# A change to a kernel

A Trainium2 kernel in raw Bass for eight cores. Each change is traced through the code before it is run; then its result is given, and at the end why.

## The inputs

From the reference program:

~~~python
kernel_name = 'mk_seq_preln_d1_jaxref_2048_7141a3'
~~~

The reference program's inputs, by name, type and shape, before any split over the cores:

~~~text
L0_attn_x: float32 [1, 16384, 2048]
L0_attn_W: float32 [2048, 2048]
L0_attn_lam_logit: float32 [4]
L0_attn_eta: float32 [4]
L0_attn_gamma: float32 [2048]
L0_attn_beta: float32 [2048]
L0_ffn_SU_ug: float32 [2048]
L0_ffn_SU_dp: float32 [8192]
L0_ffn_Wscale_ug: float32 [16384]
L0_ffn_Wscale_dp: float32 [2048]
L0_ffn_W_up: float32 [8192, 2048]
L0_ffn_W_gate: float32 [8192, 2048]
L0_ffn_W_down: float32 [2048, 8192]
~~~

## The kernel

This version passes the check below. Parts that the changes do not touch are left out, as marked.

~~~python
import numpy as np
import contextlib
import concourse.bass as bass
import concourse.mybir as mybir
from concourse.bass_utils import run_bass_kernel_spmd
F32 = mybir.dt.float32
BF16 = mybir.dt.bfloat16
AF = mybir.ActivationFunctionType
ALU = mybir.AluOpType
AX = mybir.AxisListType
NCORE = 8
T = 2048
D = 2048
J = 8192
TC = T // 128
# ... lines 16 to 21 stand in the diff
    nc = bass.Bass("TRN2", target_bir_lowering=False)
# ... lines 23 to 31 stand in the diff
    betain = nc.dram_tensor("betain", [1, D], F32, kind="ExternalInput")
    suugin = nc.dram_tensor("suugin", [1, D], F32, kind="ExternalInput")
    sudpin = nc.dram_tensor("sudpin", [64, 128], F32, kind="ExternalInput")
    wsupin = nc.dram_tensor("wsupin", [64, 128], F32, kind="ExternalInput")
    wsgin = nc.dram_tensor("wsgin", [64, 128], F32, kind="ExternalInput")
    wsdpin = nc.dram_tensor("wsdpin", [1, D], F32, kind="ExternalInput")
# ... lines 38 to 40 left out
    tmsin = nc.dram_tensor("tmsin", [128, 128], F32, kind="ExternalInput")
    mgein = nc.dram_tensor("mgein", [128, 128], F32, kind="ExternalInput")
    riotain = nc.dram_tensor("riotain", [128, 4], F32, kind="ExternalInput")
    grid4in = nc.dram_tensor("grid4in", [4, 128], F32, kind="ExternalInput")
    expoin = nc.dram_tensor("expoin", [128, PREV], F32, kind="ExternalInput")
# ... lines 46 to 55 stand in the diff
    def sb(stack, name, shape, dt=F32):
        return stack.enter_context(nc.sbuf_tensor(name, shape, dt))
    def ps(stack, name, shape, dt=F32):
        return stack.enter_context(nc.psum_tensor(name, shape, dt))
    s_const = sem("s_const")
# ... lines 61 to 78 stand in the diff
    pe_xt = sem("pe_xt")
    pe_bc = sem("pe_bc")
    pe_mrow = sem("pe_mrow")
    pe_z = sem("pe_z")
    pe_h = sem("pe_h")
# ... lines 84 to 91 stand in the diff
    dv_lam = sem("dv_lam")
    dv_scal = sem("dv_scal")
    dv_row = sem("dv_row")
# ... lines 95 to 100 left out
    dv_bc = sem("dv_bc")
# ... lines 102 to 104 left out
    dv_carry = sem("dv_carry")
    dv_x2 = sem("dv_x2")
# ... lines 107 to 113 stand in the diff
    ac_step = sem("ac_step")
    ac_sq = sem("ac_sq")
    ac_rs = sem("ac_rs")
    ac_w4 = sem("ac_w4")
    ac_xt = sem("ac_xt")
    ac_z = sem("ac_z")
# ... lines 120 to 126 stand in the diff
    tms_s = sb(top, "tms_s", [128, 128], F32)
    mge_s = sb(top, "mge_s", [128, 128], F32)
    riota_s = sb(top, "riota_s", [128, 4], F32)
    grid4_s = sb(top, "grid4_s", [4, 128], F32)
    consts = sb(top, "consts", [128, 8], F32)
# ... lines 132 to 137 left out
    bmf = sb(top, "bmf", [128, 128], F32)
    cscr = sb(top, "cscr", [128, 128], F32)
    clcoef = sb(top, "clcoef", [128, 4], BF16)
    aloc = sb(top, "aloc", [4, 128], BF16)
    amc = [sb(top, f"amc{i}", [4, 128], BF16) for i in range(2)]
# ... lines 143 to 204 stand in the diff
        pe.wait_ge(ac_lam, 3)
        pe.matmul(pstat[:, 0:4], onesr[0:1, :], srow[0:1, 4:8], start=True, stop=True)
        pe.matmul(pstat[:, 4:8], onesr[0:1, :], srow[0:1, 8:12], start=True, stop=True)
        for i in range(4):
            ins = pe.transpose(pstat[0:4, 8 + i:9 + i], srow[0:1, 4 * i:4 * i + 4],
                               i128f_s[0:1, 0:1])
        ins.then_inc(pe_scal, 1)
        pe.wait_ge(dv_scal, 3)
        for i in range(3):
            pe.wait_ge(s_row, 16 * (i + 1))
            if i:
                pe.wait_ge(dv_row, i)
            pe.transpose(pstat[:, 64 * i:64 * i + 64], rowload[0:64, :],
                         i128f_s[0:64, 0:64]).then_inc(pe_row, 1)
        for k in range(PREV):
            b = k % 2
            pe.wait_ge(dv_cast, k + 1)
            for c in range(DC):
                x0 = (3 + b) * D + c * 128
                ins = pe.matmul(pp2[:, 4 * c:4 * c + 4], wzT_s[:, x0:x0 + 128], w4b[b][:, :],
                                start=(k == 0 and c == 0), stop=(k == PREV - 1 and c == DC - 1))
            ins.then_inc(pe_pp, 1)
# ... lines 227 to 236 left out
        pe.wait_ge(s_rowb, 32)
        pe.wait_ge(dv_row, 3)
        for i, row in enumerate((gam_b, bet_b)):
            for s in range(4):
                if 4 * i + s:
                    pe.wait_ge(dv_bc, 4 * i + s)
                pe.matmul(pstat[:, 0:512], onesb[0:1, :], row[0:1, s * 512:(s + 1) * 512],
                          start=True, stop=True).then_inc(pe_bc, 1)
        pe.wait_ge(dv_bc, 8)
        pe.wait_ge(dv_pev, 1)
        pe.wait_ge(s_wz, 16 * DC)
        for s in range(4):
            if s:
                pe.wait_ge(dv_m, s)
            for c in range(DC):
                ins = pe.matmul(pstat[0:4, 0:512], pprev_bf[:, 4 * c:4 * c + 4],
                                wzT_s[:, c * D + s * 512:c * D + (s + 1) * 512],
                                start=(c == 0), stop=(c == DC - 1))
            ins.then_inc(pe_mrow, 1)
        pe.wait_ge(dv_m, 4)
        for j in range(TC):
            b = j % 2
            for hh in range(2):
                n = 2 * j + hh
                pe.wait_ge(ac_xt, (j + 1) * DC)
# ... lines 262 to 265 left out
                for c in range(DC):
                    for s in range(2):
                        e0 = c * D + hh * 1024 + s * 512
                        ins = pe.matmul(pz2[hh][:, s * 512:(s + 1) * 512],
# ... lines 270 to 272 left out
                ins.then_inc(pe_z, 1)
# ... lines 274 to 277 left out
                if n == 0:
                    pe.wait_ge(ac_xt, TC * DC)
                for s in range(2):
# ... lines 281 to 284 left out
                    ins = pe.matmul(ph2[hh][:, q], amc[b][:, :], marow[0:4, e],
                                    start=False, stop=True)
                ins.then_inc(pe_h, 1)
                for s in range(2):
                    e = slice(hh * 1024 + s * 512, hh * 1024 + (s + 1) * 512)
                    ins = pe.matmul(pz2[hh][0:4, s * 512:(s + 1) * 512], clcoef[:, :], zbf[:, e],
                                    start=True, stop=True)
                ins.then_inc(pe_cl, 1)
        pe.wait_ge(s_row, 64)
        pe.wait_ge(dv_hev, 2 * TC)
        pe.wait_ge(dv_carry, 2 * TC)
        for s in range(4):
            if s:
                pe.wait_ge(dv_bc, 8 + s)
            pe.matmul(pH[0][:, 0:512], onesr[0:1, :], su_b[0:1, s * 512:(s + 1) * 512],
                      start=True, stop=True).then_inc(pe_bc, 1)
        pe.wait_ge(dv_bc, 12)
        for j in range(TC):
            pe.wait_ge(dv_u, j + 1)
            for c in range(DC):
# ... lines 305 to 307 left out
                pe.transpose(ptB[c % 2][:, 0:128], HhB[j % 2][:, c * 128:(c + 1) * 128],
                             i128b_s[:, :]).then_inc(pe_ut, 1)
        pe.wait_ge(ac_ut, TC * DC)
        for n in range(4 * DC):
            if n >= 2:
                pe.wait_ge(ac_uh, n - 1)
            u0 = (n // 4) * T + (n % 4) * 512
# ... lines 315 to 370 stand in the diff
        def step(ins):
            steps[0] += 1
            ins.then_inc(dv_step, 1)
        def wait_step():
            dv.wait_ge(dv_step, steps[0])
# ... lines 376 to 391 left out
        dv.memset(onesb[:, :], 1.0).then_inc(dv_set, 1)
        dv.memset(carry[:, :], 0.0).then_inc(dv_set, 1)
        dv.memset(carry_bf[:, :], 0.0).then_inc(dv_set, 1)
# ... lines 395 to 399 left out
        dv.tensor_scalar_mul(srow[0:1, 12:16], srow[0:1, 4:8], 128.0).then_inc(dv_lam, 1)
        dv.wait_ge(pe_scal, 1)
# ... lines 402 to 411 stand in the diff
            wait_step()
            dv.tensor_scalar(cscr[:, :], tms_s[:, :], lnlam_b[:, k:k + 1], None,
                             ALU.mult).then_inc(dv_ex, 1)
            dv.wait_ge(ac_ex, k + 1)
            step(dv.tensor_scalar(cscr[:, :], cscr[:, :], eta_b[:, k:k + 1], None, ALU.mult))
# ... lines 417 to 429 left out
        dv.tensor_scalar(a4t[:, :], a4t[:, :], scol[0:4, 1:2], None, ALU.mult).then_inc(dv_ex, 1)
# ... lines 431 to 433 left out
        for k in range(PREV):
# ... lines 435 to 443 left out
            dv.tensor_scalar(w4f[:, :], lnlam_b[:, :], expo_s[:, k:k + 1], None,
                             ALU.mult).then_inc(dv_w4, 1)
# ... lines 446 to 467 left out
            if j >= 2:
                dv.wait_ge(pe_xt, (j - 1) * DC)
            else:
                dv.wait_ge(pe_pp, k)
            dv.tensor_scalar(Hh[g][:, :], G[g][:, :], statc[:, 1:2], statc[:, 4:5],
                             ALU.add, ALU.mult).then_inc(dv_xn, 1)
        dv.wait_ge(pe_pp, PREV)
        dv.tensor_copy(pprev_bf[:, :], pp2[:, 0:64]).then_inc(dv_pev, 1)
        for i, row in enumerate((gam_b, bet_b)):
            for s in range(4):
                dv.wait_ge(pe_bc, 4 * i + s + 1)
# ... lines 479 to 497 left out
        for j in range(TC):
            b, sp = j % 2, 8 * (j % 2)
            for hh in range(2):
# ... lines 501 to 503 left out
                if j >= 2:
                    dv.wait_ge(dv_x2, j - 1)
                dv.tensor_copy(hb2[b][:, half], ph2[hh][:, :]).then_inc(dv_hev, 1)
# ... lines 507 to 510 left out
                dv.tensor_copy(carry_bf[0:4, half], carry[0:4, half]).then_inc(dv_carry, 1)
# ... lines 512 to 526 left out
            dv.tensor_add(G[b][:, :], hb2[b][:, :], G[b][:, :]).then_inc(dv_x2, 1)
        su_scale = 1.0 / (SCALE * float(np.sqrt(D)))
        for s in range(4):
            dv.wait_ge(pe_bc, 8 + s + 1)
            dv.tensor_scalar_mul(su_b[:, s * 512:(s + 1) * 512], pH[0][:, 0:512],
                                 su_scale).then_inc(dv_bc, 1)
        dv.wait_ge(dv_bc, 12)
        for j in range(TC):
# ... lines 535 to 540 left out
            if j >= 2:
                dv.wait_ge(pe_ut, (j - 1) * DC)
# ... lines 543 to 549 left out
            for dist in (1, 2, 4, 8):
                q, g = dist * 128, DC // (2 * dist)
                vv = HhB[b][:, :].rearrange("p (g two q) -> p g two q", two=2, q=q)
# ... lines 553 to 555 left out
                step(dv.tensor_sub(vv[:, :, 1, :], vv[:, :, 0, :], vv[:, :, 1, :]))
                wait_step()
                if dist < 8:
                    step(dv.tensor_copy(vv[:, :, 0, :], t))
                    wait_step()
# ... lines 561 to 630 stand in the diff
        def rstd(sp):
            stats[0] += 1
# ... lines 633 to 637 left out
            ac.activation(statc[:, sp + 4:sp + 5], statc[:, sp + 4:sp + 5], AF.Exp,
                          scale=consts[:, 2:3]).then_inc(ac_rs, 1)
        ac.wait_ge(s_const, 16 * 11)
        ac.wait_ge(dv_set, 8)
        ac.activation(srow[0:1, 0:4], srow[0:1, 0:4], AF.Exp,
                      scale=consts[0:1, 3:4]).then_inc(ac_lam, 1)
# ... lines 644 to 654 left out
        for k in range(PREV):
# ... lines 656 to 679 left out
            for c in range(DC):
                ac.wait_ge(pe_xt, j * DC + c + 1)
# ... lines 682 to 686 left out
        for j in range(TC):
            b, sp = j % 2, 8 * (j % 2)
            for hh in range(2):
# ... lines 690 to 693 left out
                ac.copy(zbf[:, hh * 1024:(hh + 1) * 1024], pz2[hh][:, :]).then_inc(ac_z, 1)
# ... lines 695 to 699 left out
            if j >= 2:
                ac.wait_ge(dv_x2, j - 1)
# ... lines 702 to 704 left out
        for j in range(TC):
            b, sp = j % 2, 8 * (j % 2)
            ac.wait_ge(s_g[b], 16 * (16 + j // 2 + 1))
            ac.wait_ge(ac_sq, stats[0])
            if j < 2:
# ... lines 710 to 716 stand in the diff
                ac.wait_ge(pe_ut, j * DC + c + 1)
                ac.copy(uT_s[:, c * T + j * 128:c * T + (j + 1) * 128],
                        ptB[c % 2][:, 0:128]).then_inc(ac_ut, 1)
        for n in range(4 * DC):
# ... lines 721 to 738 stand in the diff
                         (grid4_s, grid4in), (expo_s, expoin), (pmask_s, pmaskin)):
            sy.dma_start(out=dst[:, :], in_=src[:, :]).then_inc(s_const, 16)
        sy.dma_start(out=srow[0:1, 0:4], in_=lamlog[:, :]).then_inc(s_const, 16)
        sy.dma_start(out=srow[0:1, 8:12], in_=etain[:, :]).then_inc(s_const, 16)
        sy.dma_start(out=rowload[:, :], in_=sudpin[:, :]).then_inc(s_row, 16)
        sy.wait_ge(dv_row, 1)
        sy.dma_start(out=rowload[:, :], in_=wsupin[:, :]).then_inc(s_row, 16)
        sy.wait_ge(pe_row, 2)
        sy.dma_start(out=rowload[:, :], in_=wsgin[:, :]).then_inc(s_row, 16)
        for j in range(TC):
            if j >= 2:
                sy.wait_ge(ac_xt, (j - 1) * DC)
            sy.dma_start(out=G[j % 2][:, :],
                         in_=xown[j * 128:(j + 1) * 128, :]).then_inc(s_g[j % 2], 16)
        for j in range(TC):
# ... lines 754 to 758 left out
            sy.dma_start(out=G[b][:, :], in_=xown[j * 128:(j + 1) * 128, :]).then_inc(s_g[b], 16)
            sy.wait_ge(dv_x2, j + 1)
            sy.dma_start(out=x2_dram[j * 128:(j + 1) * 128, :],
                         in_=G[b][:, :]).then_inc(s_x2st[b], 16)
        sy.wait_ge(pe_h, 2 * TC)
        sy.dma_start(out=su_b[0:1, :], in_=suugin[:, :]).then_inc(s_row, 16)
        for j in range(TC):
            b = j % 2
            sy.wait_ge(s_x2st[b], 16 * 8)
            if j >= 2:
# ... lines 769 to 835 stand in the diff
        for k in range(PREV):
            if k >= 3:
                gp.wait_ge(ac_w4, k - 2)
                gp.wait_ge(dv_cast, k - 2)
# ... lines 840 to 842 left out
            if k % 10 == 9 and c <= 15:
                gp.dma_start(out=wzT_s[:, c * D:(c + 1) * D],
                             in_=wzT[c * 128:(c + 1) * 128, :]).then_inc(s_wz, 16)
        gp.wait_ge(pe_pp, PREV)
        gp.wait_ge(ac_w4, PREV)
        gp.wait_ge(dv_cast, PREV)
# ... lines 849 to 878 stand in the diff
    blk.scalar(act_program)
    blk.sync(sp_program)
    blk.gpsimd(pool_program)
    top.close()
# ... lines 883 to 889 left out
def kernel(**inputs):
# ... lines 891 to 900 left out
    ws_dp = np.asarray(inputs["L0_ffn_Wscale_dp"]).reshape(1, D)
    W_up = np.asarray(inputs["L0_ffn_W_up"])
    W_gate = np.asarray(inputs["L0_ffn_W_gate"])
    W_down = np.asarray(inputs["L0_ffn_W_down"])
# ... lines 905 to 913 stand in the diff
    ti = np.arange(128, dtype=np.float32)
    tms = (ti[None, :] - ti[:, None]).astype(np.float32)
    mge = (ti[None, :] >= ti[:, None]).astype(np.float32)
# ... lines 917 to 923 stand in the diff
        "wsupin": np.ascontiguousarray(ws_ug[:J].reshape(64, 128)).astype(np.float32),
        "wsgin": np.ascontiguousarray(ws_ug[J:].reshape(64, 128)).astype(np.float32),
        "wsdpin": ws_dp.astype(np.float32),
# ... lines 927 to 931 left out
    for c in range(NCORE):
        tau = np.arange(128, dtype=np.float64)[:, None]
        jj = np.arange(PREV, dtype=np.float64)[None, :]
# ... lines 935 to 949 left out
~~~

## The check

Each version is built for the chip and then run in the instruction-level simulator with its race detector on. The run must end, and the outputs must be finite and agree with the reference within bounds. A version can fail by a data race, a semaphore race, a deadlock, NaN or inf, wrong values, a read of memory that it has not written, or a refusal by the build. The simulator fills memory that was never written with NaN and refuses most reads of bytes that still belong to an earlier tile.

## Change 1, to the kernel above

~~~diff
--- before.py
+++ after.py
@@ -16,6 +16,8 @@
 DC = D // 128
 JC = J // 128
 PREV = (NCORE - 1) * TC
+NB = D // 64
+NS = 4 * JC
 EPS = 1e-5
 SCALE = 64.0
 def build_nc():
@@ -23,9 +25,8 @@
     xfull = nc.dram_tensor("xfull", [PREV * 128, D], F32, kind="ExternalInput")
     xown = nc.dram_tensor("xown", [T, D], F32, kind="ExternalInput")
     wzT = nc.dram_tensor("wzT", [D, D], F32, kind="ExternalInput")
-    wupT = nc.dram_tensor("wupT", [D, J], F32, kind="ExternalInput")
-    wgateT = nc.dram_tensor("wgateT", [D, J], F32, kind="ExternalInput")
-    wdnT = nc.dram_tensor("wdnT", [J, D], F32, kind="ExternalInput")
+    wug = nc.dram_tensor("wug", [2 * JC, 128, DC * 128], F32, kind="ExternalInput")
+    wdn = nc.dram_tensor("wdn", [NB, 128, JC * 64], F32, kind="ExternalInput")
     lamlog = nc.dram_tensor("lamlog", [1, 4], F32, kind="ExternalInput")
     etain = nc.dram_tensor("etain", [1, 4], F32, kind="ExternalInput")
     gammain = nc.dram_tensor("gammain", [1, D], F32, kind="ExternalInput")
@@ -46,10 +47,8 @@
     pmaskin = nc.dram_tensor("pmaskin", [128, PREV], F32, kind="ExternalInput")
     yout = nc.dram_tensor("yout", [T, D], F32, kind="ExternalOutput")
     x2_dram = nc.dram_tensor("x2_dram", [T, D], F32, kind="Internal")
-    wup_bf = nc.dram_tensor("wup_bf", [D, J], BF16, kind="Internal")
-    wgate_bf = nc.dram_tensor("wgate_bf", [D, J], BF16, kind="Internal")
-    v_dram = nc.dram_tensor("v_dram", [J, T], BF16, kind="Internal")
-    v2_dram = nc.dram_tensor("v2_dram", [J, T], BF16, kind="Internal")
+    v_dram = nc.dram_tensor("v_dram", [4, 128, JC, 512], BF16, kind="Internal")
+    wdh_dram = nc.dram_tensor("wdh_dram", [NB, 128, JC, 64], BF16, kind="Internal")
     top = contextlib.ExitStack()
     def sem(name):
         return top.enter_context(nc.semaphore(name))
@@ -61,18 +60,18 @@
     s_row = sem("s_row")
     s_g = [sem("s_g0"), sem("s_g1")]
     s_x2st = [sem("s_x2st0"), sem("s_x2st1")]
-    s_slab = [sem("s_slab0"), sem("s_slab1")]
+    s_wst = [sem(f"s_wst{i}") for i in range(3)]
+    s_wdn = sem("s_wdn")
+    s_wdh = sem("s_wdh")
     s_vst = [sem("s_vst0"), sem("s_vst1")]
-    s_vq = [sem("s_vq0"), sem("s_vq1")]
-    s_v2st = [sem("s_v2st0"), sem("s_v2st1")]
-    s_v2sl = [sem("s_v2sl0"), sem("s_v2sl1")]
-    s_ep = [sem("s_ep0"), sem("s_ep1")]
-    s_y = [sem("s_y0"), sem("s_y1")]
+    s_vp = [sem(f"s_vp{i}") for i in range(8)]
+    s_wr = [sem(f"s_wr{i}") for i in range(8)]
+    s_wsd = sem("s_wsd")
+    s_x2 = [sem(f"s_x2{i}") for i in range(8)]
+    s_y = [sem(f"s_y{i}") for i in range(8)]
     s_rowb = sem("s_rowb")
     s_px = [sem("s_px0"), sem("s_px1"), sem("s_px2")]
     s_wz = sem("s_wz")
-    s_wbf = sem("s_wbf")
-    s_dn = [sem("s_dn0"), sem("s_dn1")]
     pe_scal = sem("pe_scal")
     pe_row = sem("pe_row")
     pe_pp = sem("pe_pp")
@@ -84,8 +83,10 @@
     pe_cl = sem("pe_cl")
     pe_ut = sem("pe_ut")
     pe_uh = sem("pe_uh")
-    pe_ug = sem("pe_ug")
-    pe_vh = sem("pe_vh")
+    pe_gate = sem("pe_gate")
+    pe_up = sem("pe_up")
+    pe_wh = sem("pe_wh")
+    pe_q = sem("pe_q")
     pe_dn = sem("pe_dn")
     dv_step = sem("dv_step")
     dv_set = sem("dv_set")
@@ -107,7 +108,10 @@
     dv_u = sem("dv_u")
     dv_v = sem("dv_v")
     dv_bf = sem("dv_bf")
-    dv_acc = sem("dv_acc")
+    dv_raw = sem("dv_raw")
+    dv_wh = sem("dv_wh")
+    dv_vsc = sem("dv_vsc")
+    dv_t = sem("dv_t")
     dv_y = sem("dv_y")
     ac_lam = sem("ac_lam")
     ac_ex = sem("ac_ex")
@@ -120,7 +124,8 @@
     ac_ut = sem("ac_ut")
     ac_uh = sem("ac_uh")
     ac_sil = sem("ac_sil")
-    ac_vh = sem("ac_vh")
+    ac_wc = sem("ac_wc")
+    ac_wh = sem("ac_wh")
     h128_s = sb(top, "h128_s", [128, 128], BF16)
     i128f_s = sb(top, "i128f_s", [128, 128], F32)
     i128b_s = sb(top, "i128b_s", [128, 128], BF16)
@@ -143,62 +148,77 @@
     a4t = sb(top, "a4t", [4, 128], F32)
     rowload = sb(top, "rowload", [64, 128], F32)
     sudpT = sb(top, "sudpT", [128, 64], F32)
+    vscT = sb(top, "vscT", [128, 64], F32)
     wsupT = sb(top, "wsupT", [128, 64], F32)
     wsgT = sb(top, "wsgT", [128, 64], F32)
-    marow = sb(top, "marow", [4, D], BF16)
-    carry = sb(top, "carry", [4, D], F32)
-    carry_bf = sb(top, "carry_bf", [4, D], BF16)
     pprev_bf = sb(top, "pprev_bf", [128, 64], BF16)
     expo_s = sb(top, "expo_s", [128, PREV], F32)
     pmask_s = sb(top, "pmask_s", [128, PREV], F32)
     statc = sb(top, "statc", [128, 16], F32)
     w4f = sb(top, "w4f", [128, 4], F32)
     w4b = [sb(top, f"w4b{i}", [128, 4], BF16) for i in range(2)]
-    G = [sb(top, f"G{i}", [128, D], F32) for i in range(2)]
     onesb = sb(top, "onesb", [1, 128], BF16)
     with contextlib.ExitStack() as st:
         ptA = [ps(st, f"ptA{i}", [128, 1024], BF16) for i in range(2)]
         pstat = ps(st, "pstat", [128, 512])
         pp2 = ps(st, "pp2", [128, 512])
+    K = 1024
+    arena = nc.sbuf_base
+    def at(name, shape, dt, off):
+        return nc.alloc_sbuf_tensor_at(name, shape, dt, offset=arena + off)
+    wzT_s = at("wzT_s", [128, DC * D], BF16, 0)
+    xlnT_s = at("xlnT_s", [128, DC * T], BF16, 64 * K)
+    gam_b = at("gam_b", [128, D], BF16, 128 * K)
+    bet_b = at("bet_b", [128, D], BF16, 132 * K)
+    zbf = at("zbf", [128, D], BF16, 136 * K)
+    hb2 = [at(f"hb{i}", [128, D], F32, (140 + 8 * i) * K) for i in range(2)]
+    Hh = [at(f"H{i}", [128, D], BF16, (156 + 4 * i) * K) for i in range(2)]
+    sqA = at("sqA", [128, 1024], BF16, 164 * K)
+    marow = at("marow", [4, D], BF16, 166 * K)
+    carry = at("carry", [4, D], F32, 170 * K)
+    carry_bf = at("carry_bf", [4, D], BF16, 178 * K)
+    G = [at(f"G{i}", [128, D], F32, (182 + 8 * i) * K) for i in range(2)]
+    uT_s = at("uT_s", [128, DC * T], BF16, 0)
+    HhB = [at(f"HB{i}", [128, D], BF16, (104 + 4 * i) * K) for i in range(2)]
+    G2h = at("G2h", [128, 1024], F32, 112 * K)
+    su_b = at("su_b", [128, D], F32, 116 * K)
+    btmp = at("btmp", [128, 1024], BF16, 124 * K)
+    sqB = at("sqB", [128, D], BF16, 128 * K)
+    win = at("win", [128, JC * 64], F32, 64 * K)
+    wbp = at("wbp", [128, JC * 64], BF16, 80 * K)
+    wbq = at("wbq", [128, JC * 64], BF16, 88 * K)
+    wbf = [at(f"wbf{i}", [128, JC * 64], BF16, (96 + 8 * i) * K) for i in range(2)]
+    who = at("who", [128, JC * 64], BF16, 112 * K)
+    wst = [at(f"wst{i}", [128, DC * 128], F32, (144 + 8 * i) * K) for i in range(3)]
+    wcb = [at(f"wcb{i}", [128, DC * 128], BF16, (168 + 4 * i) * K) for i in range(4)]
+    vch = [at(f"vch{i}", [128, T], BF16, (184 + 4 * i) * K) for i in range(2)]
+    silb = [at(f"silb{i}", [128, 512], F32, (192 + 2 * i) * K) for i in range(2)]
+    vb = [at(f"vb{i}", [128, JC * 512], BF16, (64 - 64 * i) * K) for i in range(2)]
+    wr = [at(f"wr{i}", [128, 8 * 4 * 64], BF16, (128 + 4 * i) * K) for i in range(8)]
+    xe = [at(f"xe{i}", [128, 512], F32, (160 + 2 * i) * K) for i in range(8)]
+    ye = [at(f"ye{i}", [128, 512], F32, (176 + 2 * i) * K) for i in range(4)]
+    wsd_b = at("wsd_b", [128, D], F32, 184 * K)
     with contextlib.ExitStack() as st:
-        wzT_s = sb(st, "wzT_s", [128, DC * D], BF16)
-        xlnT_s = sb(st, "xlnT_s", [128, DC * T], BF16)
-        gam_b = sb(st, "gam_b", [128, D], BF16)
-        bet_b = sb(st, "bet_b", [128, D], BF16)
-        zbf = sb(st, "zbf", [128, D], BF16)
-        hb2 = [sb(st, f"hb{i}", [128, D], F32) for i in range(2)]
-        Hh = [sb(st, f"H{i}", [128, D], BF16) for i in range(2)]
-        sqA = sb(st, "sqA", [128, 1024], BF16)
         ph2 = [ps(st, f"ph{i}", [128, 1024]) for i in range(2)]
         pz2 = [ps(st, f"pz{i}", [128, 1024]) for i in range(2)]
     with contextlib.ExitStack() as st:
-        uT_s = sb(st, "uT_s", [128, DC * T], BF16)
-        HhB = [sb(st, f"HB{i}", [128, D], BF16) for i in range(2)]
-        G2h = sb(st, "G2h", [128, 1024], F32)
-        su_b = sb(st, "su_b", [128, D], F32)
-        wslab = [sb(st, f"wslab{i}", [128, 16 * 256], BF16) for i in range(2)]
-        gslab = [sb(st, f"gslab{i}", [128, 16 * 256], BF16) for i in range(2)]
-        btmp = sb(st, "btmp", [128, 1024], BF16)
-        silb2 = sb(st, "silb2", [128, 1024], F32)
-        vtmp2 = sb(st, "vtmp2", [128, 1024], F32)
-        vchB = [sb(st, f"vchB{i}", [128, T], BF16) for i in range(2)]
-        with contextlib.ExitStack() as st2:
-            ptB = [ps(st2, f"ptB{i}", [128, 1024], BF16) for i in range(2)]
-            pH = [ps(st2, f"pH{i}", [128, 512]) for i in range(2)]
-        pu = [ps(st, f"pu{i}", [128, 1024]) for i in range(2)]
-        pg = [ps(st, f"pg{i}", [128, 1024]) for i in range(2)]
+        ptB = [ps(st, f"ptB{i}", [128, 1024], BF16) for i in range(2)]
+        pH = [ps(st, f"pH{i}", [128, 512]) for i in range(2)]
     with contextlib.ExitStack() as st:
-        vq = [sb(st, f"vq{i}", [128, JC * 256], BF16) for i in range(2)]
-        btmp2 = sb(st, "btmp2", [128, 32 * 256], BF16)
-        pq = [ps(st, f"pq{i}", [128, 512]) for i in range(2)]
-    with contextlib.ExitStack() as st:
-        accs = [sb(st, f"acc{i}", [128, TC * 512], F32) for i in range(2)]
-        v2sl = [sb(st, f"v2sl{i}", [128, 8 * T], BF16) for i in range(2)]
-        wdsl = [sb(st, f"wdsl{i}", [128, 8 * 512], BF16) for i in range(2)]
-        ep = [sb(st, f"ep{i}", [128, 512], F32) for i in range(2)]
-        wsdp_b = sb(st, "wsdp_b", [128, D], BF16)
-        pd = [ps(st, f"pd{i}", [128, 512]) for i in range(4)]
-    pep = pd[3]
+        bank = [ps(st, f"bank{i}", [128, 512]) for i in range(8)]
+    pu = [bank[0], bank[2], bank[4]]
+    pg = [bank[1], bank[3], bank[5]]
+    pw = [bank[6], bank[7]]
+    pd = [[bank[2], bank[3], bank[6], bank[7]], [bank[0], bank[1], bank[4], bank[5]]]
+    def wr_mov(i, k):
+        return wr[i][:, :].rearrange("p (b c d) -> p b c d", b=8, c=4)[:, :, k, :]
+    def wh_products(s):
+        out = []
+        for lag, first, last in ((6, 0, 3), (7, 3, 6), (8, 6, 8)):
+            if s >= lag and (s - lag) % 5 == 0 and (s - lag) // 5 < NB:
+                b = (s - lag) // 5
+                out += [8 * b + i for i in range(first, last)]
+        return out
     def own_after(k):
         return k // 7 if k % 7 == 6 else None
     def pe_program(pe):
@@ -315,56 +335,51 @@
             pe.matmul(pH[n % 2][:, 0:512], h128_s[:, :], uT_s[:, u0:u0 + 512],
                       start=True, stop=True).then_inc(pe_uh, 1)
         pe.wait_ge(ac_uh, 4 * DC)
-        for jc in range(JC):
-            w, jj = jc // 2, jc % 2
-            pe.wait_ge(s_slab[w % 2], 16 * 32 * (w // 2 + 1))
-            for hh in range(2):
-                n = 2 * jc + hh
-                if n >= 2:
-                    pe.wait_ge(dv_v, n - 1)
-                for dst, slab in ((pu[hh], wslab[w % 2]), (pg[hh], gslab[w % 2])):
-                    for c in range(DC):
-                        w0 = c * 256 + jj * 128
-                        for s in range(2):
-                            u0 = c * T + hh * 1024 + s * 512
-                            ins = pe.matmul(dst[:, s * 512:(s + 1) * 512], slab[:, w0:w0 + 128],
-                                            uT_s[:, u0:u0 + 512],
-                                            start=(c == 0), stop=(c == DC - 1))
-                ins.then_inc(pe_ug, 1)
-        pe.wait_ge(dv_v, 2 * JC)
-        for e in range(8):
-            p = e % 2
-            pe.wait_ge(s_vq[p], 16 * 8 * (e // 2 + 1))
-            for c in range(JC):
-                n = e * JC + c
-                if n >= 2:
-                    pe.wait_ge(ac_vh, n - 1)
-                pe.matmul(pq[c % 2][:, 0:256], h128_s[:, :], vq[p][:, c * 256:(c + 1) * 256],
-                          start=True, stop=True).then_inc(pe_vh, 1)
-        pe.wait_ge(s_rowb, 48)
-        pe.wait_ge(ac_vh, 8 * JC)
-        for s in range(4):
-            if s:
-                pe.wait_ge(dv_bc, 12 + s)
-            pe.matmul(pd[0][:, :], onesb[0:1, :], wsdp_b[0:1, s * 512:(s + 1) * 512],
-                      start=True, stop=True).then_inc(pe_bc, 1)
-        pe.wait_ge(dv_bc, 16)
-        for g in range(32):
-            p = g % 2
-            pe.wait_ge(s_v2sl[p], 16 * 4 * (g // 2 + 1))
-            pe.wait_ge(s_dn[p], 16 * 12 * (g // 2 + 1))
-            for t in range(TC):
-                n = g * TC + t
-                if t >= 3:
-                    pe.wait_ge(dv_acc, n - 2)
-                elif g:
-                    pe.wait_ge(dv_acc, n - t - 1 - (TC - 1 - t) % 3 + 1)
-                for jj in range(8):
-                    ins = pe.matmul(pd[t % 3][:, :],
-                                    v2sl[p][:, jj * T + t * 128:jj * T + (t + 1) * 128],
-                                    wdsl[p][:, jj * 512:(jj + 1) * 512],
-                                    start=(jj == 0), stop=(jj == 7))
-                ins.then_inc(pe_dn, 1)
+        for n in range(NS):
+            jc, g, r = n // 4, n % 4, n % 3
+            w = 2 * (jc % 2)
+            if g == 0:
+                pe.wait_ge(ac_wc, 4 * jc + 4)
+            if n >= 3:
+                pe.wait_ge(dv_v, n - 2)
+            for c in range(DC):
+                ins = pe.matmul(pg[r][:, :], wcb[w + 1][:, c * 128:(c + 1) * 128],
+                                uT_s[:, c * T + g * 512:c * T + (g + 1) * 512],
+                                start=(c == 0), stop=(c == DC - 1))
+            ins.then_inc(pe_gate, 1)
+            for c in range(DC):
+                ins = pe.matmul(pu[r][:, :], wcb[w][:, c * 128:(c + 1) * 128],
+                                uT_s[:, c * T + g * 512:c * T + (g + 1) * 512],
+                                start=(c == 0), stop=(c == DC - 1))
+            ins.then_inc(pe_up, 1)
+            for m in wh_products(n):
+                b, i = m // 8, m % 8
+                pe.wait_ge(dv_wh, b + 1)
+                if m >= 2:
+                    pe.wait_ge(ac_wh, m - 1)
+                pe.matmul(pw[m % 2][:, :], h128_s[:, :], wbf[b % 2][:, i * 512:(i + 1) * 512],
+                          start=True, stop=True).then_inc(pe_wh, 1)
+        pe.wait_ge(ac_wh, 8 * NB)
+        for grp in range(16):
+            tb, dq = grp // 4, grp % 4
+            if grp == 0:
+                pe.wait_ge(dv_v, NS - 2)
+            elif grp == 1:
+                pe.wait_ge(dv_v, NS)
+            else:
+                pe.wait_ge(dv_t, 4 * (grp - 1))
+            for quad in range(16):
+                n = grp * 16 + quad
+                if dq == 0 and quad % 2 == 0:
+                    pe.wait_ge(s_vp[quad // 2], 16 * (tb + 1))
+                pe.wait_ge(s_wr[n % 8], 16 * (n // 8 + 1))
+                for k in range(4):
+                    c = quad * 4 + k
+                    for t in range(4):
+                        ins = pe.matmul(pd[grp % 2][t][:, :],
+                                        vb[tb % 2][:, c * 512 + t * 128:c * 512 + (t + 1) * 128],
+                                        wr_mov(n % 8, k), start=(c == 0), stop=(c == JC - 1))
+                ins.then_inc(pe_q, 1)
     def dve_program(dv):
         steps = [0]
         stats = [0]
@@ -402,10 +417,12 @@
         dv.tensor_copy(lnlam_b[:, :], pstat[:, 0:4]).then_inc(dv_scal, 1)
         dv.tensor_copy(eta_b[:, :], pstat[:, 4:8]).then_inc(dv_scal, 1)
         dv.tensor_copy(scol[0:4, 0:4], pstat[0:4, 8:12]).then_inc(dv_scal, 1)
-        for i, (dst, k) in enumerate(((sudpT, 1.0 / (SCALE * float(np.sqrt(J)))),
+        for i, (dst, k) in enumerate(((sudpT, 1.0),
                                       (wsupT, SCALE), (wsgT, SCALE))):
             dv.wait_ge(pe_row, i + 1)
             dv.tensor_scalar_mul(dst[:, :], pstat[:, 64 * i:64 * i + 64], k).then_inc(dv_row, 1)
+        dv.wait_ge(dv_row, 3)
+        dv.tensor_mul(vscT[:, :], wsupT[:, :], sudpT[:, :]).then_inc(dv_vsc, 1)
         step(dv.memset(bmf[:, :], 0.0))
         dv.wait_ge(dv_scal, 3)
         for k in range(4):
@@ -561,70 +578,62 @@
                 else:
                     dv.tensor_copy(vv[:, :, 0, :], t).then_inc(dv_u, 1)
                     dv.wait_ge(dv_u, j + 1)
-        for jc in range(JC):
-            for hh in range(2):
-                n = 2 * jc + hh
-                dv.wait_ge(ac_sil, n + 1)
-                if n:
-                    dv.wait_ge(dv_v, n)
-                if jc >= 2:
-                    dv.wait_ge(s_vst[jc % 2], 16 * (jc // 2))
-                step(dv.scalar_tensor_tensor(vtmp2[:, :], pu[hh][:, :], wsupT[:, jc:jc + 1],
-                                             silb2[:, :], ALU.mult, ALU.mult))
-                wait_step()
-                dv.tensor_scalar(vchB[jc % 2][:, hh * 1024:(hh + 1) * 1024], vtmp2[:, :],
-                                 sudpT[:, jc:jc + 1], None, ALU.mult).then_inc(dv_v, 1)
-        for e in range(8):
-            p = e % 2
-            dv.wait_ge(ac_vh, (e + 1) * JC)
-            for dist in (1, 2, 4, 8, 16, 32):
-                q, g = dist * 256, JC // (2 * dist)
-                vv = vq[p][:, :].rearrange("q (g two q2) -> q g two q2", two=2, q2=q)
-                t = btmp2[:, 0:g * q].rearrange("q (g q2) -> q g q2", q2=q)
-                step(dv.tensor_add(t, vv[:, :, 0, :], vv[:, :, 1, :]))
-                wait_step()
-                step(dv.tensor_sub(vv[:, :, 1, :], vv[:, :, 0, :], vv[:, :, 1, :]))
-                wait_step()
-                if dist < 32:
-                    step(dv.tensor_copy(vv[:, :, 0, :], t))
-                    wait_step()
-                else:
-                    dv.tensor_copy(vv[:, :, 0, :], t).then_inc(dv_bf, 1)
-                    dv.wait_ge(dv_bf, e + 1)
-        for s in range(4):
-            dv.wait_ge(pe_bc, 12 + s + 1)
-            dv.tensor_scalar_mul(wsdp_b[:, s * 512:(s + 1) * 512], pd[0][:, :],
-                                 SCALE).then_inc(dv_bc, 1)
-        dv.wait_ge(dv_bc, 16)
-        dv.wait_ge(s_v2st[0], 16 * 8 * 4)
-        dv.wait_ge(s_v2st[1], 16 * 8 * 4)
-        def epilogue(ihq):
-            for t in range(TC):
-                n = ihq * TC + t
-                acc = accs[ihq % 2][:, t * 512:(t + 1) * 512]
-                dv.wait_ge(s_ep[t % 2], 16 * (n // 2 + 1))
-                if n:
-                    dv.wait_ge(dv_y, n)
-                dv.wait_ge(dv_acc, (ihq * 8 + 7) * TC + t + 1)
-                step(dv.tensor_mul(pep[:, :], acc, wsdp_b[:, ihq * 512:(ihq + 1) * 512]))
-                wait_step()
-                dv.tensor_add(ep[t % 2][:, :], ep[t % 2][:, :], pep[:, :]).then_inc(dv_y, 1)
-        for ihq in range(4):
-            for sg in range(8):
-                for t in range(TC):
-                    n = (ihq * 8 + sg) * TC + t
-                    acc = accs[ihq % 2][:, t * 512:(t + 1) * 512]
-                    dv.wait_ge(pe_dn, n + 1)
-                    if sg == 0:
-                        if ihq >= 2:
-                            dv.wait_ge(dv_y, (ihq - 1) * TC)
-                        dv.tensor_copy(acc, pd[t % 3][:, :]).then_inc(dv_acc, 1)
-                    else:
-                        dv.wait_ge(dv_acc, n - TC + 1)
-                        dv.tensor_add(acc, acc, pd[t % 3][:, :]).then_inc(dv_acc, 1)
-                if sg == 2 and ihq > 0:
-                    epilogue(ihq - 1)
-        epilogue(3)
+        def halves(buf, dist):
+            vv = buf[:, :].rearrange("p (g two q) -> p g two q", two=2, q=dist * 64)
+            return vv[:, :, 0, :], vv[:, :, 1, :]
+        def wh_op(b, k):
+            lvl, sub = k // 2, k % 2
+            src = (win, wbp, wbq, wbp, wbq, wbp)[lvl]
+            dst = (wbp, wbq, wbp, wbq, wbp, wbf[b % 2])[lvl]
+            lo, hi = halves(src, 1 << lvl)
+            out = halves(dst, 1 << lvl)[sub]
+            if sub == 0:
+                if lvl == 0:
+                    dv.wait_ge(s_wdn, 16 * (b + 1))
+                if lvl == 5 and b >= 2:
+                    dv.wait_ge(pe_wh, 8 * (b - 1))
+                if b or lvl:
+                    dv.wait_ge(dv_bf, 12 * b + 2 * lvl)
+                dv.tensor_add(out, lo, hi).then_inc(dv_bf, 1)
+            elif lvl == 0:
+                dv.tensor_sub(out, lo, hi).then_inc(dv_raw, 1)
+                dv.wait_ge(dv_raw, b + 1)
+                dv.sem_inc(dv_bf, 1)
+            elif lvl == 5:
+                dv.tensor_sub(out, lo, hi).then_inc(dv_wh, 1)
+                dv.wait_ge(dv_wh, b + 1)
+                dv.sem_inc(dv_bf, 1)
+            else:
+                dv.tensor_sub(out, lo, hi).then_inc(dv_bf, 1)
+        dv.wait_ge(pe_ut, TC * DC)
+        dv.wait_ge(dv_vsc, 1)
+        for n in range(NS):
+            jc, g, r = n // 4, n % 4, n % 3
+            dv.wait_ge(ac_sil, n + 1)
+            dv.wait_ge(pe_up, n + 1)
+            if g == 0 and jc >= 2:
+                dv.wait_ge(s_vst[jc % 2], 16 * (jc // 2))
+            dv.scalar_tensor_tensor(vch[jc % 2][:, g * 512:(g + 1) * 512], pu[r][:, :],
+                                    vscT[:, jc:jc + 1], silb[n % 2][:, :],
+                                    ALU.mult, ALU.mult).then_inc(dv_v, 1)
+            if n // 5 < NB:
+                for k in ((0,), (1,), (2, 3, 4), (5, 6, 7), (8, 9, 10, 11))[n % 5]:
+                    wh_op(n // 5, k)
+        dv.wait_ge(s_wsd, 16)
+        for grp in range(16):
+            dq = grp % 4
+            dv.wait_ge(pe_q, 16 * (grp + 1))
+            for t in range(4):
+                n = 4 * grp + t
+                if n >= 4:
+                    dv.wait_ge(dv_y, n - 3)
+                dv.tensor_mul(ye[t][:, :], pd[grp % 2][t][:, :],
+                              wsd_b[:, dq * 512:(dq + 1) * 512]).then_inc(dv_t, 1)
+            for t in range(4):
+                n = 4 * grp + t
+                dv.wait_ge(dv_t, n + 1)
+                dv.wait_ge(s_x2[n % 8], 16 * (n // 8 + 1))
+                dv.tensor_add(xe[n % 8][:, :], xe[n % 8][:, :], ye[t][:, :]).then_inc(dv_y, 1)
     def act_program(ac):
         steps = [0]
         stats = [0]
@@ -710,7 +719,7 @@
                 ac.wait_ge(dv_x2, TC)
             else:
                 ac.wait_ge(dv_u, j - 1)
-            ac.activation(vchB[0][:, :], G[b][:, :], AF.Square,
+            ac.activation(sqB[:, :], G[b][:, :], AF.Square,
                           accum_out=statc[:, sp + 2:sp + 3]).then_inc(ac_sq, 1)
             rstd(sp)
             for c in range(DC):
@@ -721,18 +730,56 @@
             u0 = (n // 4) * T + (n % 4) * 512
             ac.wait_ge(pe_uh, n + 1)
             ac.copy(uT_s[:, u0:u0 + 512], pH[n % 2][:, 0:512]).then_inc(ac_uh, 1)
-        for n in range(2 * JC):
-            jc = n // 2
-            ac.wait_ge(pe_ug, n + 1)
+        def cast(jc, part):
+            i, h = 2 * jc + part // 2, part % 2
+            ac.wait_ge(s_wst[i % 3], 16 * (i // 3 + 1))
+            if jc >= 2:
+                ac.wait_ge(pe_up, 4 * (jc - 1))
+            ac.copy(wcb[i % 4][:, h * 1024:(h + 1) * 1024],
+                    wst[i % 3][:, h * 1024:(h + 1) * 1024]).then_inc(ac_wc, 1)
+        ac.wait_ge(dv_u, TC)
+        for part in range(4):
+            cast(0, part)
+        for n in range(NS):
+            jc, g = n // 4, n % 4
+            ac.wait_ge(pe_gate, n + 1)
+            if n >= 2:
+                ac.wait_ge(dv_v, n - 1)
+            ac.activation(silb[n % 2][:, :], pg[n % 3][:, :], AF.Silu,
+                          scale=wsgT[:, jc:jc + 1]).then_inc(ac_sil, 1)
+            if jc + 1 < JC:
+                cast(jc + 1, g)
             if n:
-                ac.wait_ge(dv_v, n)
-            ac.activation(silb2[:, :], pg[n % 2][:, :], AF.Silu,
-                          scale=wsgT[:, jc:jc + 1]).then_inc(ac_sil, 1)
-        for e in range(8):
-            for c in range(JC):
-                ac.wait_ge(pe_vh, e * JC + c + 1)
-                ac.copy(vq[e % 2][:, c * 256:(c + 1) * 256],
-                        pq[c % 2][:, 0:256]).then_inc(ac_vh, 1)
+                for m in wh_products(n - 1):
+                    b, i = m // 8, m % 8
+                    ac.wait_ge(pe_wh, m + 1)
+                    if b and i == 0:
+                        ac.wait_ge(s_wdh, 16 * b)
+                    ac.mul(who[:, i * 512:(i + 1) * 512], pw[m % 2][:, :],
+                           1.0 / float(np.sqrt(J))).then_inc(ac_wh, 1)
+        def load_x2(n):
+            tb, dq, t = n // 16, n // 4 % 4, n % 4
+            r = (tb * 4 + t) * 128
+            if n >= 8:
+                ac.wait_ge(s_y[n % 8], 16 * (n // 8))
+            ac.dma_start(out=xe[n % 8][:, :],
+                         in_=x2_dram[r:r + 128, dq * 512:(dq + 1) * 512]).then_inc(s_x2[n % 8], 16)
+        ac.wait_ge(pe_up, NS)
+        ac.wait_ge(ac_wc, NS)
+        for n in range(8):
+            load_x2(n)
+        for n in range(64):
+            tb, dq, t = n // 16, n // 4 % 4, n % 4
+            r = (tb * 4 + t) * 128
+            ac.wait_ge(dv_y, n + 1)
+            ac.dma_start(out=yout[r:r + 128, dq * 512:(dq + 1) * 512],
+                         in_=xe[n % 8][:, :]).then_inc(s_y[n % 8], 16)
+            if n % 4 == 3 and n + 8 < 64 + 4:
+                for k in range(n + 5, n + 9):
+                    if 8 <= k < 64:
+                        load_x2(k)
+        for i in range(8):
+            ac.wait_ge(s_y[i], 16 * 8)
     def sp_program(sy):
         for dst, src in ((h128_s, h128in), (i128f_s, i128fin), (i128b_s, i128bin),
                          (tms_s, tmsin), (mge_s, mgein), (riota_s, riotain),
@@ -769,67 +816,61 @@
                 sy.wait_ge(dv_u, j - 1)
             sy.dma_start(out=G[b][:, :],
                          in_=x2_dram[j * 128:(j + 1) * 128, :]).then_inc(s_g[b], 16)
-        def slab(w):
-            for dst, src in ((wslab[w % 2], wup_bf), (gslab[w % 2], wgate_bf)):
-                for c in range(DC):
-                    sy.dma_start(out=dst[:, c * 256:(c + 1) * 256],
-                                 in_=src[c * 128:(c + 1) * 128, w * 256:(w + 1) * 256]
-                                 ).then_inc(s_slab[w % 2], 16)
-        sy.wait_ge(s_wbf, 16 * 32)
-        slab(0)
-        for jc in range(JC):
-            w = jc // 2
-            if jc % 2 == 0 and w + 1 < JC // 2:
-                if w >= 1:
-                    sy.wait_ge(pe_ug, 4 * w)
-                slab(w + 1)
-            sy.wait_ge(dv_v, 2 * jc + 2)
-            sy.dma_start(out=v_dram[jc * 128:(jc + 1) * 128, :],
-                         in_=vchB[jc % 2][:, :]).then_inc(s_vst[jc % 2], 16)
+        def load_w(i):
+            if i >= 3:
+                sy.wait_ge(ac_wc, 2 * (i - 2))
+            sy.dma_start(out=wst[i % 3][:, :], in_=wug[i, :, :]).then_inc(s_wst[i % 3], 16)
+        def load_v(tb, p):
+            sy.dma_start(out=vb[tb % 2][:, p * 4096:(p + 1) * 4096],
+                         in_=v_dram[tb, :, p * 8:(p + 1) * 8, :].rearrange("q c t -> q (c t)")
+                         ).then_inc(s_vp[p], 16)
+        def load_wr(n):
+            dq, quad = n // 16 % 4, n % 16
+            sy.dma_start(out=wr[n % 8][:, :].rearrange("q (b k) -> q b k", b=8),
+                         in_=wdh_dram[dq * 8:(dq + 1) * 8, :, quad * 4:(quad + 1) * 4, :]
+                         .rearrange("b q c d -> q b (c d)")).then_inc(s_wr[n % 8], 16)
+        sy.wait_ge(dv_x2, TC)
+        sy.dma_start(out=win[:, :], in_=wdn[0, :, :]).then_inc(s_wdn, 16)
+        for i in range(3):
+            load_w(i)
+        for n in range(NS):
+            if n % 2 == 0 and n // 2 + 3 < 2 * JC:
+                load_w(n // 2 + 3)
+            if n % 5 == 2 and n // 5 + 1 < NB:
+                sy.wait_ge(dv_raw, n // 5 + 1)
+                sy.dma_start(out=win[:, :], in_=wdn[n // 5 + 1, :, :]).then_inc(s_wdn, 16)
+            if n == 180:
+                sy.wait_ge(s_wdh, 16 * NB)
+                for m in range(4):
+                    load_wr(m)
+            if n >= 184 and n % 8 == 0:
+                p = (n - 184) // 8
+                if p < 5:
+                    sy.wait_ge(s_vst[0], 16 * 20)
+                    sy.wait_ge(s_vst[1], 16 * 20)
+                    load_v(0, p)
+            if n == 208 or n == 240:
+                p = 5 if n == 208 else 6
+                sy.wait_ge(s_vst[0], 16 * 4 * (p + 1))
+                sy.wait_ge(s_vst[1], 16 * 4 * (p + 1))
+                load_v(0, p)
+        sy.wait_ge(ac_wc, NS)
+        for m in range(4, 8):
+            load_wr(m)
         sy.wait_ge(s_vst[0], 16 * 32)
         sy.wait_ge(s_vst[1], 16 * 32)
-        for e in range(8):
-            p = e % 2
-            if e >= 2:
-                sy.wait_ge(s_v2st[p], 16 * 8 * (e // 2))
-            for cg in range(8):
-                src = v_dram[cg * 1024:(cg + 1) * 1024, e * 256:(e + 1) * 256]
-                dst = vq[p][:, cg * 2048:(cg + 1) * 2048]
-                sy.dma_start(out=dst.rearrange("q (c t) -> q c t", t=256),
-                             in_=src.rearrange("(c q) t -> q c t", q=128)).then_inc(s_vq[p], 16)
-            sy.wait_ge(dv_bf, e + 1)
-            for cg in range(8):
-                dst = v2_dram[cg * 1024:(cg + 1) * 1024, e * 256:(e + 1) * 256]
-                src = vq[p][:, cg * 2048:(cg + 1) * 2048]
-                sy.dma_start(out=dst.rearrange("(c q) t -> q c t", q=128),
-                             in_=src.rearrange("q (c t) -> q c t", t=256)).then_inc(s_v2st[p], 16)
-        def epilogue(ihq):
-            cols = slice(ihq * 512, (ihq + 1) * 512)
-            for t in range(TC):
-                n, b = ihq * TC + t, t % 2
-                if n >= 2:
-                    sy.wait_ge(s_y[b], 16 * (n // 2))
-                sy.dma_start(out=ep[b][:, :],
-                             in_=x2_dram[t * 128:(t + 1) * 128, cols]).then_inc(s_ep[b], 16)
-                sy.wait_ge(dv_y, n + 1)
-                sy.dma_start(out=yout[t * 128:(t + 1) * 128, cols],
-                             in_=ep[b][:, :]).then_inc(s_y[b], 16)
-        sy.wait_ge(s_v2st[0], 16 * 8 * 4)
-        sy.wait_ge(s_v2st[1], 16 * 8 * 4)
-        for ihq in range(4):
-            for sg in range(8):
-                g = ihq * 8 + sg
-                if g >= 2:
-                    sy.wait_ge(pe_dn, (g - 1) * TC)
-                for jj in range(4):
-                    r = (sg * 8 + jj) * 128
-                    sy.dma_start(out=v2sl[g % 2][:, jj * T:(jj + 1) * T],
-                                 in_=v2_dram[r:r + 128, :]).then_inc(s_v2sl[g % 2], 16)
-                if sg == 2 and ihq > 0:
-                    epilogue(ihq - 1)
-        epilogue(3)
-        sy.wait_ge(s_y[0], 16 * 32)
-        sy.wait_ge(s_y[1], 16 * 32)
+        load_v(0, 7)
+        sy.wait_ge(dv_v, NS)
+        sy.wait_ge(ac_sil, NS)
+        sy.dma_start(out=wsd_b[:, :], in_=wsdpin[0:1, :].broadcast_to([128, D])).then_inc(s_wsd, 16)
+        for n in range(8, 256):
+            tb, q = n // 64, n % 64
+            sy.wait_ge(pe_q, n - 7)
+            load_wr(n)
+            if tb < 3 and q >= 16 and q % 4 == 0 and q < 48:
+                if tb and q == 16:
+                    sy.wait_ge(pe_q, 64 * tb)
+                load_v(tb + 1, (q - 16) // 4)
     def pool_program(gp):
         gp.dma_start(out=gam_b[0:1, :], in_=gammain[:, :]).then_inc(s_rowb, 16)
         gp.dma_start(out=bet_b[0:1, :], in_=betain[:, :]).then_inc(s_rowb, 16)
@@ -849,30 +890,21 @@
         for c in range(5):
             gp.dma_start(out=wzT_s[:, c * D:(c + 1) * D],
                          in_=wzT[c * 128:(c + 1) * 128, :]).then_inc(s_wz, 16)
-        for dst, src in ((wup_bf, wupT), (wgate_bf, wgateT)):
-            for c in range(DC):
-                gp.dma_start(out=dst[c * 128:(c + 1) * 128, :],
-                             in_=src[c * 128:(c + 1) * 128, :]).then_inc(s_wbf, 16)
-        gp.wait_ge(pe_vh, 8 * JC)
-        gp.wait_ge(dv_bf, 8)
-        gp.wait_ge(s_v2st[0], 16 * 8 * 4)
-        gp.wait_ge(s_v2st[1], 16 * 8 * 4)
-        gp.dma_start(out=wsdp_b[0:1, :], in_=wsdpin[:, :]).then_inc(s_rowb, 16)
-        for g in range(32):
-            ihq, sg = g // 8, g % 8
-            if g >= 2:
-                gp.wait_ge(pe_dn, (g - 1) * TC)
-            for jj in range(4, 8):
-                r = (sg * 8 + jj) * 128
-                gp.dma_start(out=v2sl[g % 2][:, jj * T:(jj + 1) * T],
-                             in_=v2_dram[r:r + 128, :]).then_inc(s_dn[g % 2], 16)
-            for jj in range(8):
-                r = (sg * 8 + jj) * 128
-                gp.dma_start(out=wdsl[g % 2][:, jj * 512:(jj + 1) * 512],
-                             in_=wdnT[r:r + 128, ihq * 512:(ihq + 1) * 512]
-                             ).then_inc(s_dn[g % 2], 16)
-        gp.wait_ge(s_dn[0], 16 * 12 * 16)
-        gp.wait_ge(s_dn[1], 16 * 12 * 16)
+        for n in range(NS):
+            if n % 4 == 3:
+                jc = n // 4
+                gp.wait_ge(dv_v, n + 1)
+                gp.dma_start(out=v_dram[:, :, jc, :].rearrange("b q t -> q b t"),
+                             in_=vch[jc % 2][:, :].rearrange("q (b t) -> q b t", b=4)
+                             ).then_inc(s_vst[jc % 2], 16)
+            if n >= 9 and (n - 9) % 5 == 0 and (n - 9) // 5 < NB:
+                b = (n - 9) // 5
+                gp.wait_ge(ac_wh, 8 * (b + 1))
+                gp.dma_start(out=wdh_dram[b, :, :, :].rearrange("q c d -> q (c d)"),
+                             in_=who[:, :]).then_inc(s_wdh, 16)
+        gp.wait_ge(s_wdh, 16 * NB)
+        gp.wait_ge(s_vst[0], 16 * 32)
+        gp.wait_ge(s_vst[1], 16 * 32)
     blk = top.enter_context(nc.Block())
     blk.tensor(pe_program)
     blk.vector(dve_program)
@@ -905,9 +937,12 @@
     xf = np.ascontiguousarray(x.reshape(NCORE * T, D))
     xprev = np.ascontiguousarray(xf[:PREV * 128, :])
     wzT = np.ascontiguousarray(W.T)
-    wupT = np.ascontiguousarray(W_up.T)
-    wgateT = np.ascontiguousarray(W_gate.T)
-    wdnT = np.ascontiguousarray(W_down.T)
+    def by_j(w):
+        return w.reshape(JC, 128, DC, 128).transpose(0, 3, 2, 1).reshape(JC, 128, DC * 128)
+    wug = np.ascontiguousarray(np.stack([by_j(W_up), by_j(W_gate)], axis=1)
+                               ).reshape(2 * JC, 128, DC * 128)
+    wdn = np.ascontiguousarray(W_down.reshape(NB, 64, JC, 128).transpose(0, 3, 2, 1)
+                               ).reshape(NB, 128, JC * 64)
     h128 = (_hadamard(128)).astype(ml_dtypes.bfloat16)
     i128b = np.eye(128, dtype=np.float32).astype(ml_dtypes.bfloat16)
     i128f = np.eye(128, dtype=np.float32)
@@ -917,7 +952,7 @@
     riota = np.repeat((127.0 - ti)[:, None], 4, axis=1).astype(np.float32)
     grid4 = np.repeat(ti[None, :], 4, axis=0).astype(np.float32)
     common = {
-        "wzT": wzT, "wupT": wupT, "wgateT": wgateT, "wdnT": wdnT,
+        "wzT": wzT, "wug": wug, "wdn": wdn,
         "lamlog": lam_logit.astype(np.float32), "etain": eta.astype(np.float32),
         "gammain": gamma.astype(np.float32), "betain": beta.astype(np.float32),
         "suugin": su_ug.astype(np.float32), "sudpin": su_dp.astype(np.float32),
~~~

### Trace

1. The hunks, in order.
- Constants: NB = 2048/64 = 32, NS = 4*64 = 256.
- DRAM: `wug`, `wdn`, `wdh_dram` and a re-shaped `v_dram` replace the transposed weights and `v2_dram`.
- Semaphores: new `s_wst`, `s_wdn`, `s_wdh`, `s_vp`, `s_wr`, `s_wsd`, `s_x2`, `s_y` x8, `pe_gate`, `pe_up`, `pe_wh`, `pe_q`, `dv_raw`, `dv_wh`, `dv_vsc`, `dv_t`, `ac_wc`, `ac_wh`.
- SBUF: fixed offsets over `arena`. PSUM: eight `bank` tiles mapped to `pu`, `pg`, `pw`, `pd`.
- PE: gate/up loop with interleaved `wh_products`, then the down projection.
- DVE: `vscT`, `wh_op`, the new product loop and the epilogue.
- ACT: `sqB`, `cast`, Silu, `who`, x2/y DMAs.
- SP and Pool: new load and store loops.
- Host: `by_j` and `wdn` packing.

2. Host layout and scales. `wug[2*jc]` is up and `[2*jc+1]` is gate, each [128 d, DC*128 j]. PE reads `wcb[w+1]` for gate and `wcb[w]` for up with w = 2*(jc%2), and `cast` writes `wcb[i % 4]` with i = 2*jc + part//2, so they agree. Old factors were 1/(SCALE*sqrt(J)) on sudp and SCALE on wsdp. The new ones are 1.0, 1/sqrt(J) in `who`, and an unscaled `wsd_b`, whose product is equal. The Hadamard moves from v to W_down, which is legitimate because the matrix is symmetric.

3. SBUF overlays. Phase one ends at 190+8 = 198 KiB, the sum of the same buffers as before (64+64+4+4+4+16+8+2+4+8+4+16), so growth is only `vscT`.
- Does `win` at 64-80 KiB overwrite `xlnT_s` too early? SP has `sy.wait_ge(dv_x2, TC)`, after the last `pe_h` and hence after the z matmuls.
- `wcb3` at 180-184 KiB touches `G0`; ACT first waits `dv_u, TC`.
- `vb[0]` at 64-128 KiB covers `win`, `wbf` and `who`; its first load, at n=184, follows `s_wdh, 16*NB` at n=180.
- `vb[1]` covers `uT_s`; its first load waits `pe_q` 9, past every up matmul.

These close.

4. Weight casts. `load_w(3)` waits `ac_wc` 2, both halves of i=0. `cast(2, 0)` waits `pe_up` 4, the last reader of jc=0. At the last, `cast(63, .)` brings `ac_wc` to 256 = NS, matching `pe.wait_ge(ac_wc, 4*63+4)`. Closed.

5. `pu`/`pg` reuse. At n=3, r=0 again, PE waits `dv_v` 1, so slot 0's product has read `pu[0]`, and Silu 0 read `pg[0]` before that. At the end, group 0 uses banks 2,3,6,7 after `dv_v` 254: slots 254 and 255 sit in banks 4,5 and 0,1. Group 1 waits for 256. Banks hold.

6. DVE blocks. Block b runs twelve ops at n = 5b..5b+4: lists of 1, 1, 3, 3 and 4. Each level's first op waits `dv_bf` 12b+2*lvl, which needs both halves of every earlier level. Level 5 ends with `dv_wh` b+1 at n=5b+4. The add half of level 5 increments only `dv_bf`, while PE waits on `dv_wh`; the later subtract is on the same queue, which the Trainium skill's PSUM page describes as strict FIFO. That leaves a possible, not certain, doubt about completion order.

7. The `pw` rotation has two banks, `pw = [bank[6], bank[7]]`. The schedule is `for lag, first, last in ((6, 0, 3), (7, 3, 6), (8, 6, 8))`. Hand run: s=0..5 gives nothing. At s=6, lag 6, b=0, the list is [0, 1, 2]. At s=7 it is [3, 4, 5], and at s=8 [6, 7]. So one PE slot issues three products into two banks. Does the evacuation of the first one happen in time for the third?

8. PE side at n=6: gate matmuls, `pe_gate` becomes 7; up matmuls, `pe_up` becomes 7; then products. `dv_wh` 1 arrives from DVE slot 4, which only needs `pe_up` 5. m=0 goes to `pw[0]`, m=1 to `pw[1]`. For m=2 the code runs `if m >= 2: pe.wait_ge(ac_wh, m - 1)`, that is `ac_wh >= 1`. PE cannot pass this to slot 7's gate matmuls, because its stream is in order.

9. ACT side. The only increment of `ac_wh` is `ac.mul(who[...], pw[m % 2]...).then_inc(ac_wh, 1)` in `for m in wh_products(n - 1)`. At ACT n=6 the list is `wh_products(5)`, empty. At n=7 it is `wh_products(6)` = [0, 1, 2], so product 0 is drained only there. But that iteration starts with `ac.wait_ge(pe_gate, n + 1)`, that is `pe_gate >= 8`.

10. Can anything else supply `pe_gate` 8? Its only increment is on the last gate matmul of each PE slot, and slots 0..6 give exactly 7. The eighth belongs to slot 7, behind PE's wait on `ac_wh` 1. So PE waits for ACT's product 0, and ACT waits for PE's gate 7. Could ACT slot 6 help through `cast(2, 2)`? It increments `ac_wc`, not `ac_wh`. DVE finishes slot 6 and then waits `ac_sil` 8; SP and Pool stall behind them. No schedule opens this loop.

11. Remaining waits, briefly. `load_wr(n)` waits `pe_q` n-7, the last reader of slot n%8. `load_x2(8)` waits `s_y[0]` 16. `wr_mov` gives 8x64 = 512 moving columns. `wsd_b` waits for all `vch` stores. None of these is reached.

12. Weighing. The queue-order doubt of step 6 is at most possible, whereas the cycle in steps 7-10 is certain on every schedule, at slot 6 of the first weight block: `pe_gate` rests at 7 and `ac_wh` at 0. The forecast is that the run stops there with engines waiting on each other.

Verdict before the run: it deadlocks (chance of passing: 3 in 100).

### Result

The version deadlocked.

~~~text
DeadlockException: Deadlock detected!
simulate(): machine quiescent with 5 timeline(s) still parked — deadlock:
  Core 0: PE waits for ACT, ACT waits for PE.
  Core 0: PE is stuck at I-5010 (EventSemaphore, just before kernel.py:360): ac_wh (Sem204) is 0 and must be >= 1. ACT I-27305 (Activation, kernel.py:758) would add 1, but comes 7 instructions after I-27298, where ACT is stuck; 255 more instructions would add to it.
  Core 0: ACT is stuck at I-27298 (EventSemaphore, just before kernel.py:748): pe_gate (Sem162) is 7 and must be >= 8. PE I-5028 (Matmult, kernel.py:346) would add 1, but comes 18 instructions after I-5010, where PE is stuck; 248 more instructions would add to it.
  Core 0: PL is stuck at I-30972 (EventSemaphore, just before kernel.py:897): dv_v (Sem185) is 7 and must be >= 8. DVE I-22451 (TensorScalarPtr, kernel.py:616) would add 1, but comes 2 instructions after I-22449, where DVE is stuck; 248 more instructions would add to it.
  Core 0: SP is stuck at I-29760 (EventSemaphore, just before kernel.py:822): ac_wc (Sem203) is 11 and must be >= 12. ACT I-27303 (TensorCopy, kernel.py:738) would add 1, but comes 5 instructions after I-27298, where ACT is stuck; 244 more instructions would add to it.
  Core 0: DVE is stuck at I-22449 (EventSemaphore, just before kernel.py:616): ac_sil (Sem202) is 7 and must be >= 8. ACT I-27300 (Activation, kernel.py:748) would add 1, but comes 2 instructions after I-27298, where ACT is stuck; 248 more instructions would add to it.
~~~

## Trying a fix

Steps 7-10 found this fault: PE stops at slot 6, product 2, with ac_wh 0 of 1, while ACT's slot 7 holds product 0's drain behind pe_gate 7 of 8. The lag table must give each slot at most two products, one per pw bank.

~~~diff
--- before.py
+++ after.py
@@ -215,5 +215,5 @@
     def wh_products(s):
         out = []
-        for lag, first, last in ((6, 0, 3), (7, 3, 6), (8, 6, 8)):
+        for lag, first, last in ((6, 0, 2), (7, 2, 4), (8, 4, 6), (9, 6, 8)):
             if s >= lag and (s - lag) % 5 == 0 and (s - lag) // 5 < NB:
                 b = (s - lag) // 5
~~~

Slot 6 issues only products 0 and 1. Slot 7 signals pe_gate 8 before product 2 waits, so ACT drains that pair. Lags 6 to 9 keep blocks separate. The last block ends at PE slot 164 and ACT slot 165, before SP's n == 180. Pool's wait at n = 9 + 5b ends with ACT slot 10 + 5b, which needs no later store. The unreached down projection remains the main risk, though its counts and overlays close by hand. Chance of passing: 86 in 100.

The patched version passed the check.

The run confirms that two products a slot clear the cycle, in simulation only, as the patched version was not run on a chip. The patch cures the fault and adds no wait; a block's products now span four slots, the last one slot later. "must give each slot at most two products" is too strong: draining `wh_products(n)` in ACT's own slot n, after `pe_gate` n + 1, would also open the cycle.

## Why change 1 failed

Before the drain that a producer's wait needs, the consumer may not wait for anything that depends, directly or through other engines, on what the producer issues behind that wait. The old code kept this rule: PE's `pe.wait_ge(ac_vh, n - 1)` also rotated two banks, but ACT's copy waited only for `pe_vh`. The change put the drain of a slot's products behind the next slot's gate, and gave a slot a third product, whose wait needs the first one's drain. The semaphore waits form a cycle on any timing, so a chip would hang too.

The trace in hindsight. The forecast was right, by the real cause; steps 7 to 10 decided it. Step 3 is right about `win` over `xlnT_s` but incomplete: `wst` at 144 to 168 KiB also overlays `hb2`, `Hh`, `sqA` and `marow`, which it left unchecked. Step 8 is too strong in saying that DVE slot 4 "only needs `pe_up` 5": that slot also waits `ac_sil` 5, which ACT gives in its own slot 4, so nothing changes. Step 6's doubt about level 5 completion is not settled by the deadlock; the patched version keeps those lines and passed the race detector, which settles nothing about the chip. The host packing of step 2 is printed, but the symmetry of the Hadamard matrix rests on `_hadamard`, which is left out.

To carry over. When a producer issues more items per slot than it has banks, check that the consumer's drain of the first item does not stand behind a wait for the producer's next slot.
